# A change to a kernel

A Trainium2 kernel in Tile for eight cores. Each change is traced through the code before it is run; then its result is given, and at the end why.

## The inputs

From the reference program:

~~~python
kernel_name = 'mk_metaformer_d1_conv_nchw256_r4_f57372'
_drawn_inputs = setup_float32
def setup_float32(seed: int=0):
    np.random.seed(seed)
    _w = jnp.asarray
    def _rec_inputs():
        import jax
        import jax.numpy as jnp
        _gk = jax.random.key(0)
        x = -7.109e-05 + 0.9999 * jax.random.normal(jax.random.fold_in(_gk, 1), (16, 64, 32, 32), jnp.float32)
        return x
    x = _rec_inputs()
    def _L0_conv_setup():
        import jax, jax.numpy as jnp
        import numpy as np
        B, C, H, W_ = (16, 64, 32, 32)
        key = jax.random.key(0)
        k1, k2 = jax.random.split(key)
        x = jax.random.normal(k1, (B, C, H, W_), dtype=jnp.float32)
        Wm = jax.random.normal(k2, (C, C), dtype=jnp.float32) * (1.0 / np.sqrt(C))
        b = jnp.zeros((C,), dtype=jnp.float32)
        return {'x': x, 'W': Wm, 'b': b}
    _L0_conv_all = _L0_conv_setup()
    _L0_conv_in = {k: v for k, v in _L0_conv_all.items() if k in ('W', 'b')}
    del _L0_conv_all
    def _L0_ffn_setup():
        import math
        import jax, jax.numpy as jnp
        import numpy as np
        CAPACITY_FACTOR = 1.25
        key = jax.random.key(0)
        ks = jax.random.split(key, 5)
        B, L, D, F, E = (8, 2048, 64, 256, 8)
        h = jax.random.normal(ks[0], (B, L, D), dtype=jnp.float32)
        gate_w = jax.random.normal(ks[1], (D, E), dtype=jnp.float32) * 0.02
        gate_b = jnp.zeros((E,), dtype=jnp.float32)
        w1 = jax.random.normal(ks[2], (E, D, F), dtype=jnp.float32) * (1.0 / math.sqrt(D))
        b1 = jnp.zeros((E, F), dtype=jnp.float32)
        w2 = jax.random.normal(ks[3], (E, F, D), dtype=jnp.float32) * (1.0 / math.sqrt(F))
        b2 = jnp.zeros((E, D), dtype=jnp.float32)
        return {'h': h, 'gate_w': gate_w, 'gate_b': gate_b, 'w1': w1, 'b1': b1, 'w2': w2, 'b2': b2}
    _L0_ffn_all = _L0_ffn_setup()
    _L0_ffn_in = {k: v for k, v in _L0_ffn_all.items() if k in ('gate_w', 'gate_b', 'w1', 'b1', 'w2', 'b2')}
    del _L0_ffn_all
    return {'x': x, 'L0_conv_W': _L0_conv_in['W'], 'L0_conv_b': _L0_conv_in['b'], 'L0_ffn_gate_w': _L0_ffn_in['gate_w'], 'L0_ffn_gate_b': _L0_ffn_in['gate_b'], 'L0_ffn_w1': _L0_ffn_in['w1'], 'L0_ffn_b1': _L0_ffn_in['b1'], 'L0_ffn_w2': _L0_ffn_in['w2'], 'L0_ffn_b2': _L0_ffn_in['b2']}
def setup_float32(seed=0):
    import zlib
    import numpy as np
    out = dict(_drawn_inputs(seed))
    spreads = {'L0_conv_b': (0.0, 0.529),
     'L0_ffn_gate_b': (0.0, 0.1),
     'L0_ffn_b1': (0.0, 0.8),
     'L0_ffn_b2': (0.0, 0.8)}
    factors = {}
    for name, (base, spread) in spreads.items():
        noise = np.random.default_rng([zlib.crc32(name.encode()), seed]).standard_normal(out[name].shape)
        drawn = base * np.exp(spread * noise) if base else spread * noise
        out[name] = jnp.asarray(drawn.astype(out[name].dtype))
    for name, factor in factors.items():
        out[name] = (out[name] * factor).astype(out[name].dtype)
    return out
def setup_inputs():
    return {k: jnp.asarray(v).astype(jnp.bfloat16) for k, v in setup_float32(0).items()}
~~~

## The kernel

This version passes the check below. Lines that stand in the diff are not repeated here, as marked.

~~~python
import numpy as np
import ml_dtypes
from concourse import mybir, bass
from concourse.libnrt import (
    PhysicalAddress,
    get_dma_mask_from_physical,
    logical_to_physical_core_id,
)
CAP = 2560.0
def input_shard_spec():
    return {"x": (("core_a", "core_b", "hbm"), None, None, None)}
def _consts():
    I64 = np.eye(64)
    J64 = np.ones((64, 64))
    C = I64 - J64 / 64.0
    Z = np.zeros((64, 64))
    cm = np.block([[C, Z], [Z, C]])
    dup0 = np.block([[C, C], [Z, Z]])
    dup1 = np.block([[Z, Z], [C, C]])
    blk = np.block([[J64, Z], [Z, J64]]) / 64.0
    ident = np.eye(128)
    p = np.arange(128)
    tri = (p[:, None] < p[None, :]).astype(np.float64)
    s, e = p // 8, p % 8
    trs = ((s[:, None] < s[None, :]) & (e[:, None] == e[None, :])).astype(np.float64)
    etot = (e[:, None] == np.arange(8)[None, :]).astype(np.float64)
# ... lines 27 to 45 stand in the diff
    nc = tc.nc
    bf = mybir.dt.bfloat16
    f32 = mybir.dt.float32
    ALU = mybir.AluOpType
    ACT = mybir.ActivationFunctionType
    AX = mybir.AxisListType
    V, S, G, T = nc.vector, nc.scalar, nc.gpsimd, nc.tensor
    ca_np, cb_np, cf_np = _consts()
    ca_d = nc.inline_tensor(ca_np, name="ca")
    cb_d = nc.inline_tensor(cb_np, name="cb")
    cf_d = nc.inline_tensor(cf_np, name="cf")
    lt = np.zeros((8, 64), np.float32)
# ... lines 58 to 332 stand in the diff
~~~

## The check

Each version is built for the chip and then run in the instruction-level simulator with its race detector on. The run must end, and the outputs must be finite and agree with the reference within bounds. A version can fail by a data race, a semaphore race, a deadlock, NaN or inf, wrong values, a read of memory that it has not written, or a refusal by the build. The simulator fills memory that was never written with NaN and refuses most reads of bytes that still belong to an earlier tile. Tile gives a tile its slot at its first write; tiles of one tag take their slots in the order in which the code first writes them, while other ready work may be reordered; a deadlock over slots is found when the kernel is built.

## Change 1, to the kernel above

~~~diff
--- before.py
+++ after.py
@@ -27,19 +27,21 @@
     blk2 = np.zeros((128, 2))
     blk2[:64, 0] = 1 / 64.0
     blk2[64:, 1] = 1 / 64.0
-    Zb = np.zeros((64, 64))
-    sums = np.block([[Zb, I64, Zb], [Zb, I64, Zb]])
+    bm16 = np.zeros((128, 16))
+    bm16[:64, :8] = 1
+    bm16[64:, 8:] = 1
+    sums = np.block([[Z, I64, Z], [Z, I64, Z]])
     sel = np.zeros((128, 2, 4, 128))
     for b in range(2):
         for j in range(4):
             for l in range(2):
-                sel[b * 8 + 2 * j + l, b, j, l * 64:(l + 1) * 64] = 1.0
+                sel[l * 8 + j * 2 + b, b, j, l * 64:(l + 1) * 64] = 1.0
     sel = sel.reshape(128, 1024)
     ramp = np.tile(np.arange(8, 0, -1)[None, :], (128, 1))
     ones = np.ones((128, 1))
-    a = np.concatenate([cm, blk, dup0, dup1], axis=1)
-    b = np.concatenate([ident, blk2, ramp, ones, tri, trs, etot, sums, sel], axis=1)
-    f = np.concatenate([blk, cm], axis=1).astype(np.float32)
+    a = np.concatenate([cm, blk, ident, blk2, bm16, ramp, ones], axis=1)
+    b = np.concatenate([dup0, dup1, tri, trs, etot, sums, sel], axis=1)
+    f = np.concatenate([blk, cm, -64.0 * blk], axis=1).astype(np.float32)
     bf = ml_dtypes.bfloat16
     return a.astype(bf), b.astype(bf), f
 def kernel(tc, ins, outs):
@@ -58,275 +60,396 @@
     for r in range(8):
         lt[r, : 8 * r] = 1.0
     lt_d = nc.inline_tensor(lt, name="lt")
-    with tc.sbuf_pool(name="sbuf", bufs=1) as sb, tc.psum_pool(name="ps", bufs=1) as pp:
+    with (
+        tc.sbuf_pool(name="sbuf", bufs=1) as sb,
+        tc.psum_pool(name="ps", bufs=1) as pp,
+        tc.tile_pool(name="dr", bufs=1, space=bass.MemoryType.DRAM) as dr,
+    ):
         def tl(name, shape, dt=bf):
             return sb.tile(shape, dt, name=name)
-        x = tl("x", [128, 1024])
-        nc.sync.dma_start(out=x[:], in_=ins["x"][:, :, :, :].rearrange("b c h w -> (b c) (h w)"))
-        ca = tl("ca_sb", [128, 512])
-        nc.scalar.dma_start(out=ca[:], in_=ca_d[:, :])
-        cf = tl("cf_sb", [128, 256], f32)
-        nc.scalar.dma_start(out=cf[:], in_=cf_d[:, :])
-        NB = cb_np.shape[1]
-        cb = tl("cb_sb", [128, NB])
-        nc.scalar.dma_start(out=cb[:], in_=cb_d[:, :])
-        cm, blk, dup = ca[:, 0:128], ca[:, 128:256], ca[:, 256:512]
+        cnt = [0]
+        def bank(b, shape, dt=f32):
+            cnt[0] += 1
+            return pp.tile(shape, dt, name=f"b{b}_{cnt[0]}", offset=b * 2048)
+        ENG = mybir.EngineType
+        with tc.manual_schedule(engines={ENG.PE, ENG.Activation, ENG.DVE}):
+            _body(tc, ins, outs, tl, bank, dr, ca_d, cb_d, cf_d, lt_d, ca_np.shape[1], cb_np.shape[1])
+def _body(tc, ins, outs, tl, bank, dr, ca_d, cb_d, cf_d, lt_d, NA, NB):
+    nc = tc.nc
+    bf = mybir.dt.bfloat16
+    f32 = mybir.dt.float32
+    ALU = mybir.AluOpType
+    ACT = mybir.ActivationFunctionType
+    AX = mybir.AxisListType
+    V, S, G, T = nc.vector, nc.scalar, nc.gpsimd, nc.tensor
+    HS = (0, 1)
+    def mm(out, lhsT, rhs, start=True, stop=True):
+        T.matmul(out, lhsT, rhs, start=start, stop=stop)
+    def tt(out, in0, in1, op):
+        V.tensor_tensor(out=out, in0=in0, in1=in1, op=op)
+    xsrc = ins["x"][:, :, :, :].rearrange("b c h w -> (b c) (h w)")
+    x = [tl(f"x{h}", [128, 512]) for h in HS]
+    ca = tl("ca_sb", [128, NA])
+    cf = tl("cf_sb", [128, 384], f32)
+    cb = tl("cb_sb", [128, NB])
+    Wd = tl("Wd", [128, 2, 64])
+    gwd = tl("gwd", [128, 2, 8])
+    bb = tl("bb", [128, 1])
+    gbb = tl("gbb", [128, 8])
+    b1p = tl("b1p", [128, 512])
+    b2p = tl("b2p", [128, 128])
+    oti = [tl(f"oti{h}", [128, 512]) for h in HS]
+    w1 = tl("w1", [128, 4, 256])
+    w2 = tl("w2", [128, 2, 8, 64])
+    ltm = tl("ltm", [1, 64], f32)
+    W, gw = ins["L0_conv_W"], ins["L0_ffn_gate_w"]
+    cbv = ins["L0_conv_b"][:].rearrange("(c o) -> c o", o=1)
+    b1, b2 = ins["L0_ffn_b1"], ins["L0_ffn_b2"]
+    nc.scalar.dma_start(out=ca[:], in_=ca_d[:, :])
+    nc.sync.dma_start(out=x[0][:], in_=xsrc[:, 0:512])
+    S.preload_act_table_set("natural_log_exp_and_others")
+    for b in range(2):
+        nc.sync.dma_start(out=Wd[b * 64:b * 64 + 64], in_=W[:, :].unsqueeze(1).broadcast_to([64, 2, 64]))
+    nc.sync.dma_start(out=x[1][:], in_=xsrc[:, 512:1024])
+    nc.gpsimd.dma_start(out=cf[:], in_=cf_d[:, :])
+    for b in range(2):
+        nc.gpsimd.dma_start(out=bb[b * 64:b * 64 + 64], in_=cbv)
+    for b in range(2):
+        nc.sync.dma_start(out=gwd[b * 64:b * 64 + 64], in_=gw[:, :].unsqueeze(1).broadcast_to([64, 2, 8]))
+    nc.gpsimd.dma_start(out=gbb[:], in_=ins["L0_ffn_gate_b"][:].rearrange("(o e) -> o e", o=1).broadcast_to([128, 8]))
+    nc.sync.dma_start(out=cb[:], in_=cb_d[:, :])
+    G.memset(oti[0][:], 0.0)
+    G.memset(b1p[:], 0.0)
+    G.memset(b2p[:], 0.0)
+    G.memset(oti[1][:], 0.0)
+    nc.sync.dma_start(out=w1[:], in_=ins["L0_ffn_w1"][:, :, :].rearrange("(j l) c f -> (l c) j f", l=2))
+    for k in range(2):
+        nc.sync.dma_start(out=w2[:, k], in_=ins["L0_ffn_w2"][:, k * 128:(k + 1) * 128, :].rearrange("e f d -> f e d"))
+    for b in range(2):
+        nc.sync.dma_start(out=b1p[16 + 8 * b:24 + 8 * b, 256 * b:256 * b + 256], in_=b1[:, :])
+        nc.sync.dma_start(out=b2p[16 + 8 * b:24 + 8 * b, 64 * b:64 * b + 64], in_=b2[:, :])
+    pid = nc.sync.partition_id()
+    nc.sync.dma_start(out=ltm[:], in_=lt_d[bass.ds(pid, 1), :])
+    otd = [dr.tile([16, 512], bf, name=f"otd{h}") for h in HS]
+    def cutter(t):
         o = [0]
         def cut(n):
-            a = cb[:, o[0]:o[0] + n]
+            a = t[:, o[0]:o[0] + n]
             o[0] += n
             return a
-        ident, blk2, ramp, ones1, tri, trs, etot, sums, sel = [cut(n) for n in (128, 2, 8, 1, 128, 128, 8, 192, 1024)]
-        blkf, cmf = cf[:, 0:128], cf[:, 128:256]
-        Wb = tl("Wb", [128, 128])
-        G.memset(Wb[:], 0.0)
-        gwb = tl("gwb", [128, 16])
-        G.memset(gwb[:], 0.0)
-        b1p = tl("b1p", [128, 512])
-        G.memset(b1p[:], 0.0)
-        b2p = tl("b2p", [128, 128])
-        G.memset(b2p[:], 0.0)
-        oti = tl("oti", [128, 1024])
-        G.memset(oti[:], 0.0)
-        bb = tl("bb", [128, 1])
-        gbb = tl("gbb", [128, 8])
-        land = tl("land", [128, 8, 1024])
-        W = ins["L0_conv_W"]
-        nc.sync.dma_start(out=Wb[0:64, 0:64], in_=W[:, :])
-        nc.sync.dma_start(out=Wb[64:128, 64:128], in_=W[:, :])
-        gw = ins["L0_ffn_gate_w"]
-        nc.sync.dma_start(out=gwb[0:64, 0:8], in_=gw[:, :])
-        nc.sync.dma_start(out=gwb[64:128, 8:16], in_=gw[:, :])
-        cbv = ins["L0_conv_b"][:].rearrange("(c o) -> c o", o=1)
-        nc.sync.dma_start(out=bb[0:64, :], in_=cbv)
-        nc.sync.dma_start(out=bb[64:128, :], in_=cbv)
-        nc.sync.dma_start(out=gbb[:], in_=ins["L0_ffn_gate_b"][:].rearrange("(o e) -> o e", o=1).broadcast_to([128, 8]))
-        w1 = tl("w1", [128, 4, 256])
-        nc.sync.dma_start(out=w1[:], in_=ins["L0_ffn_w1"][:, :, :].rearrange("(j l) c f -> (l c) j f", l=2))
-        w2 = tl("w2", [128, 2, 8, 64])
-        for k in range(2):
-            nc.sync.dma_start(out=w2[:, k], in_=ins["L0_ffn_w2"][:, k * 128:(k + 1) * 128, :].rearrange("e f d -> f e d"))
-        b1 = ins["L0_ffn_b1"]
-        b2 = ins["L0_ffn_b2"]
+        return cut
+    cut = cutter(ca)
+    cm, blk, ident, blk2, bm16, ramp, ones1 = [cut(n) for n in (128, 128, 128, 2, 16, 8, 1)]
+    cut = cutter(cb)
+    dup0, dup1, tri, trs, etot, sums, sel = [cut(n) for n in (128, 128, 128, 128, 8, 192, 1024)]
+    dup = cb[:, 0:256]
+    cut = cutter(cf)
+    blkf, cmf, nbm = [cut(128) for _ in range(3)]
+    e6 = tl("e6", [128, 1], f32)
+    V.memset(e6[:], 1e-6)
+    e5 = tl("e5", [128, 1], f32)
+    V.memset(e5[:], 1e-5)
+    one = tl("one", [128, 1], f32)
+    V.memset(one[:], 1.0)
+    onesf = tl("onesf", [1, 128], f32)
+    V.memset(onesf[:], 1.0)
+    XC = [bank(h, [128, 512]) for h in HS]
+    sq = [tl(f"sq{h}", [128, 512]) for h in HS]
+    sq0 = tl("sq0s", [128, 1], f32)
+    xc0 = tl("xc0", [128, 1], f32)
+    mm(XC[0][:], cm, x[0][:])
+    S.activation(sq0[:], XC[0][:, 0:1], ACT.Square)
+    V.tensor_copy(out=xc0[:], in_=XC[0][:, 0:1])
+    pw = bank(7, [128, 128], bf)
+    T.transpose(pw[:], Wd[:].rearrange("p a c -> p (a c)"), ident)
+    WT = tl("WT", [128, 128], f32)
+    tt(WT[:], pw[:], nbm, ALU.mult)
+    v0 = bank(5, [128, 1])
+    mm(v0[:], blkf, sq0[:])
+    S.activation(sq[0][:], XC[0][:], ACT.Square)
+    nz = bank(4, [128, 1])
+    mm(nz[:], WT[:], xc0[:])
+    nb = tl("nb", [128, 1], f32)
+    V.tensor_scalar(out=nb[:], in0=bb[:], scalar1=-1.0, scalar2=None, op0=ALU.mult)
+    rs0 = tl("rs0", [128, 2], f32)
+    S.activation(rs0[:, 0:1], v0[:], ACT.Ln, bias=e6[:])
+    S.activation(rs0[:, 1:2], rs0[:, 0:1], ACT.Exp, scale=-0.5)
+    gg = tl("gg", [128, 3], f32)
+    S.activation(gg[:, 0:1], nz[:], ACT.Exp, scale=rs0[:, 1:2], bias=nb[:])
+    S.activation(gg[:, 1:2], gg[:, 0:1], ACT.Ln, bias=one[:])
+    S.activation(gg[:, 2:3], gg[:, 1:2], ACT.Exp, scale=-1.0)
+    g = gg[:, 2:3]
+    mm(XC[1][:], cm, x[1][:])
+    gwp = bank(6, [128, 16])
+    mm(gwp[:], cm, gwd[:].rearrange("p a e -> p (a e)"))
+    VB = [bank(2 + h, [128, 512]) for h in HS]
+    mm(VB[0][:], blk, sq[0][:])
+    gwc = tl("gwc", [128, 18], f32)
+    gwh = tl("gwh", [128, 2, 16])
+    gbf = tl("gbf", [128, 8], f32)
+    V.tensor_copy(out=gwc[:, 16:18], in_=blk2)
+    tt(gwc[:, 0:16], gwp[:], bm16, ALU.mult)
+    V.tensor_copy(out=gwh[:, 0], in_=gwc[:, 0:16])
+    tt(gwh[:, 1], gwc[:, 0:16], gwh[:, 0], ALU.subtract)
+    xtile = lambda t: x[t // 4][:, (t % 4) * 128:(t % 4 + 1) * 128]
+    stile = lambda t: sq[t // 4][:, (t % 4) * 128:(t % 4 + 1) * 128]
+    S.activation(sq[1][:], XC[1][:], ACT.Square)
+    TE = [bank(4 + h, [128, 4, 18]) for h in HS]
+    def te(h):
+        for t in range(4):
+            mm(TE[h][:, t, 0:16], xtile(4 * h + t), gwh[:, 0], True, False)
+            mm(TE[h][:, t, 0:16], xtile(4 * h + t), gwh[:, 1], False, True)
+            mm(TE[h][:, t, 16:18], stile(4 * h + t), blk2)
+    te(0)
+    GQ = tl("GQ", [128, 18], f32)
+    V.tensor_scalar(out=GQ[:], in0=gwc[:], scalar1=g, scalar2=None, op0=ALU.mult)
+    qp = bank(7, [128, 18])
+    mm(qp[:], cmf, GQ[:])
+    te(1)
+    mm(VB[1][:], blk, sq[1][:])
+    rsq = tl("rsq", [128, 4])
+    V.tensor_copy(out=rsq[:, 0:2], in_=GQ[:, 16:18])
+    V.tensor_scalar(out=rsq[:, 2:4], in0=GQ[:, 16:18], scalar1=g, scalar2=None, op0=ALU.mult)
+    gqh = tl("gqh", [128, 2, 18])
+    V.tensor_copy(out=gqh[:, 0], in_=qp[:])
+    tt(gqh[:, 1], qp[:], gqh[:, 0], ALU.subtract)
+    V.tensor_copy(out=gbf[:], in_=gbb[:])
+    gdup = tl("gdup", [128, 256])
+    V.tensor_scalar(out=gdup[:], in0=dup, scalar1=g, scalar2=None, op0=ALU.mult)
+    TL = [bank(6 + h, [128, 4, 22]) for h in HS]
+    for h in HS:
+        for t in range(4):
+            mm(TL[h][:, t, 0:18], xtile(4 * h + t), gqh[:, 0], True, False)
+            mm(TL[h][:, t, 0:18], xtile(4 * h + t), gqh[:, 1], False, True)
+            mm(TL[h][:, t, 18:22], stile(4 * h + t), rsq[:])
+    sm = lambda n, k=2, dt=f32: [tl(f"{n}{h}", [128, 4, k], dt) for h in HS]
+    r, lv, uu, w, lv2, r2, sq2, mx, pr = [sm(n) for n in ("r_", "lv", "uu", "w_", "lv2", "r2", "sq2", "mx", "pr")]
+    gm = sm("gm", 2, bf)
+    s8 = lambda n, dt=f32: [tl(f"{n}{h}", [128, 4, 2, 8], dt) for h in HS]
+    L, E_ = s8("L"), s8("E")
+    Gm = s8("Gm", bf)
+    OO = [tl(f"OO{h}", [128, 4, 32]) for h in HS]
+    OH = tl("OH", [128, 2, 8, 8])
+    bc = lambda a: a.unsqueeze(3).broadcast_to([128, 4, 2, 8])
+    f16 = lambda a: a.rearrange("p t b e -> p (t b) e")
+    ts = lambda h: slice(4 * h, 4 * h + 4)
+    lnv = [tl(f"lnv{h}", [128, 512], f32) for h in HS]
+    Rb = [tl(f"Rb{h}", [128, 512]) for h in HS]
+    t1 = [tl(f"t1{h}", [128, 512]) for h in HS]
+    for h in HS:
+        S.activation(lv[h][:], TE[h][:, :, 16:18], ACT.Ln, bias=e6[:])
+        S.activation(r[h][:], lv[h][:], ACT.Exp, scale=-0.5)
+    S.activation(lnv[0][:], VB[0][:], ACT.Ln, bias=e6[:])
+    S.activation(Rb[0][:], lnv[0][:], ACT.Exp, scale=-0.5)
+    for h in HS:
+        S.activation(uu[h][:], TL[h][:, :, 16:18], ACT.Square)
+    S.activation(lnv[1][:], VB[1][:], ACT.Ln, bias=e6[:])
+    for h in HS:
+        tt(L[h][:], TL[h][:, :, 0:16].rearrange("p t (b e) -> p t b e", b=2), bc(r[h][:]), ALU.mult)
+    for h in HS:
+        tt(w[h][:], TL[h][:, :, 20:22], uu[h][:], ALU.subtract)
+    for h in HS:
+        tt(w[h][:], w[h][:], r[h][:], ALU.mult)
+    for h in HS:
+        V.scalar_tensor_tensor(out=w[h][:], in0=TL[h][:, :, 18:20], scalar=2.0, in1=w[h][:], op0=ALU.mult, op1=ALU.add)
+    for h in HS:
+        tt(w[h][:], w[h][:], r[h][:], ALU.mult)
+    for h in HS:
+        tt(w[h][:], TE[h][:, :, 16:18], w[h][:], ALU.add)
+    for h in HS:
+        S.activation(lv2[h][:], w[h][:], ACT.Ln, bias=e5[:])
+    for h in HS:
+        S.activation(r2[h][:], lv2[h][:], ACT.Exp, scale=-0.5)
+    S.activation(Rb[1][:], lnv[1][:], ACT.Exp, scale=-0.5)
+    for h in HS:
+        S.activation(sq2[h][:], lv2[h][:], ACT.Exp, scale=0.5)
+    for h in HS:
+        tt(L[h][:], TE[h][:, :, 0:16].rearrange("p t (b e) -> p t b e", b=2), L[h][:], ALU.add)
+    tt(t1[0][:], XC[0][:], Rb[0][:], ALU.mult)
+    for h in HS:
+        tt(L[h][:], L[h][:], bc(r2[h][:]), ALU.mult)
+    for h in HS:
+        tt(f16(L[h][:]), f16(L[h][:]), gbf[:].unsqueeze(1).broadcast_to([128, 8, 8]), ALU.add)
+    for h in HS:
+        V.tensor_reduce(out=mx[h][:], in_=L[h][:], axis=AX.X, op=ALU.max)
+    for h in HS:
+        tt(L[h][:], L[h][:], bc(mx[h][:]), ALU.subtract)
+    for h in HS:
+        V.scalar_tensor_tensor(out=f16(Gm[h][:]), in0=f16(L[h][:]), scalar=0.0, in1=ramp.unsqueeze(1).broadcast_to([128, 8, 8]), op0=ALU.is_ge, op1=ALU.mult)
+    for h in HS:
+        V.tensor_reduce(out=gm[h][:], in_=Gm[h][:], axis=AX.X, op=ALU.max)
+    oh = lambda h: OH[:, :, ts(h)].rearrange("p b t e -> p t b e")
+    for h in HS:
+        tt(oh(h), Gm[h][:], bc(gm[h][:]), ALU.is_equal)
+    def oo(h):
+        for l in range(2):
+            V.tensor_copy(
+                out=OO[h][:, :, 8 * l:8 * l + 8].rearrange("p t (j b) -> p t b j", b=2),
+                in_=oh(h).rearrange("p t b (j l) -> p t b j l", l=2)[:, :, :, :, l])
+        tt(OO[h][:, :, 16:32].rearrange("p t (b e) -> p t b e", b=2), oh(h), bc(sq2[h][:]), ALU.mult)
+    oo(0)
+    hdt = [tl(f"hd{h}", [128, 2, 2, 256]) for h in HS]
+    hd = [hdt[q // 2][:, q % 2].rearrange("p b t -> p (b t)") for q in range(4)]
+    qs = lambda q: slice((q % 2) * 256, (q % 2) * 256 + 256)
+    HB = (2, 3, 0, 1)
+    def mkhd(h):
+        hp = [bank(HB[2 * h + b], [128, 512]) for b in range(2)]
         for b in range(2):
-            nc.sync.dma_start(out=b1p[16 + 8 * b:24 + 8 * b, 256 * b:256 * b + 256], in_=b1[:, :])
-            nc.sync.dma_start(out=b2p[16 + 8 * b:24 + 8 * b, 64 * b:64 * b + 64], in_=b2[:, :])
-        pid = nc.sync.partition_id()
-        ltm = tl("ltm", [1, 64], f32)
-        nc.sync.dma_start(out=ltm[:], in_=lt_d[bass.ds(pid, 1), :])
-        PA = pp.tile([128, 2, 512], f32, name="PA")
-        PB = pp.tile([128, 2, 512], f32, name="PB")
-        PC = pp.tile([128, 2, 512], f32, name="PC")
-        PM = pp.tile([128, 512], f32, name="PM")
-        PY = pp.tile([128, 512], f32, name="PY")
-        e6 = tl("e6", [128, 1], f32)
-        V.memset(e6[:], 1e-6)
-        e5 = tl("e5", [128, 1], f32)
-        V.memset(e5[:], 1e-5)
-        def mm(out, lhsT, rhs, start=True, stop=True):
-            T.matmul(out, lhsT, rhs, start=start, stop=stop)
-        pw = PY[:].bitcast(bf)[:, 0:128]
-        T.transpose(pw, Wb[:], ident)
-        WT = tl("WT", [128, 128], f32)
-        V.tensor_copy(out=WT[:], in_=pw)
-        nb = tl("nb", [128, 1], f32)
-        V.tensor_scalar(out=nb[:], in0=bb[:], scalar1=-1.0, scalar2=None, op0=ALU.mult)
-        gbf = tl("gbf", [128, 8], f32)
-        V.tensor_copy(out=gbf[:], in_=gbb[:])
-        mm(PY[:, 128:144], cm, gwb[:])
-        gwc = tl("gwc", [128, 18], f32)
-        V.tensor_copy(out=gwc[:, 0:16], in_=PY[:, 128:144])
-        V.tensor_copy(out=gwc[:, 16:18], in_=blk2)
-        gwh = tl("gwh", [128, 2, 16])
-        V.tensor_copy(out=gwh[:, 0], in_=gwc[:, 0:16])
-        V.tensor_tensor(out=gwh[:, 1], in0=gwc[:, 0:16], in1=gwh[:, 0], op=ALU.subtract)
-        sq = tl("sq", [128, 1024])
-        Rb = tl("Rb", [128, 1024])
-        lnv = tl("lnv", [128, 1024], f32)
-        xc0 = tl("xc0", [128, 1], f32)
-        sq0 = tl("sq0", [128, 1], f32)
-        for h in range(2):
-            mm(PA[:, h], cm, x[:, h * 512:(h + 1) * 512])
-        V.tensor_copy(out=xc0[:], in_=PA[:, 0, 0:1])
-        V.tensor_tensor(out=sq0[:], in0=xc0[:], in1=xc0[:], op=ALU.mult)
-        mm(PY[:, 200:201], blkf, sq0[:])
-        S.activation(sq[:], PA[:].rearrange("p a b -> p (a b)"), ACT.Square)
-        rs0 = tl("rs0", [128, 2], f32)
-        S.activation(rs0[:, 0:1], PY[:, 200:201], ACT.Ln, bias=e6[:])
-        S.activation(rs0[:, 1:2], rs0[:, 0:1], ACT.Exp, scale=-0.5)
-        xn0 = tl("xn0", [128, 1], f32)
-        V.tensor_tensor(out=xn0[:], in0=xc0[:], in1=rs0[:, 1:2], op=ALU.mult)
-        mm(PY[:, 201:202], WT[:], xn0[:])
-        gg = tl("gg", [128, 2], f32)
-        S.activation(gg[:, 0:1], PY[:, 201:202], ACT.Exp, scale=-1.0, bias=nb[:])
-        V.tensor_scalar(out=gg[:, 0:1], in0=gg[:, 0:1], scalar1=1.0, scalar2=None, op0=ALU.add)
-        V.reciprocal(out=gg[:, 1:2], in_=gg[:, 0:1])
-        g = gg[:, 1:2]
-        for h in range(2):
-            mm(PB[:, h], blk, sq[:, h * 512:(h + 1) * 512])
-        S.activation(lnv[:], PB[:].rearrange("p a b -> p (a b)"), ACT.Ln, bias=e6[:])
-        S.activation(Rb[:], lnv[:], ACT.Exp, scale=-0.5)
-        GQ = tl("GQ", [128, 18], f32)
-        V.tensor_scalar(out=GQ[:], in0=gwc[:], scalar1=g, scalar2=None, op0=ALU.mult)
-        mm(PY[:, 208:226], cmf, GQ[:])
-        gqh = tl("gqh", [128, 2, 18])
-        V.tensor_copy(out=gqh[:, 0], in_=PY[:, 208:226])
-        V.tensor_tensor(out=gqh[:, 1], in0=PY[:, 208:226], in1=gqh[:, 0], op=ALU.subtract)
-        rsq = tl("rsq", [128, 6])
-        V.tensor_copy(out=rsq[:, 0:2], in_=blk2)
-        V.tensor_copy(out=rsq[:, 2:4], in_=GQ[:, 16:18])
-        V.tensor_scalar(out=rsq[:, 4:6], in0=GQ[:, 16:18], scalar1=g, scalar2=None, op0=ALU.mult)
-        gdup = tl("gdup", [128, 256])
-        V.tensor_scalar(out=gdup[:], in0=dup, scalar1=g, scalar2=None, op0=ALU.mult)
-        TM = PM[:, 0:320].rearrange("p (t k) -> p t k", t=8)
-        for t in range(8):
-            xt = x[:, t * 128:(t + 1) * 128]
-            st = sq[:, t * 128:(t + 1) * 128]
-            mm(TM[:, t, 0:16], xt, gwh[:, 0], True, False)
-            mm(TM[:, t, 0:16], xt, gwh[:, 1], False, True)
-            mm(TM[:, t, 16:34], xt, gqh[:, 0], True, False)
-            mm(TM[:, t, 16:34], xt, gqh[:, 1], False, True)
-            mm(TM[:, t, 34:40], st, rsq[:])
-        t1 = tl("t1", [128, 1024])
-        V.tensor_tensor(out=t1[:], in0=PA[:].rearrange("p a b -> p (a b)"), in1=Rb[:], op=ALU.mult)
-        sm = lambda n, k=2: tl(n, [128, 8, k], f32)
-        lv, r, uu, w, var2, lv2, r2, sq2 = [sm(n) for n in ("lv", "r_", "uu", "w_", "var2", "lv2", "r2", "sq2")]
-        S.activation(lv[:], TM[:, :, 34:36], ACT.Ln, bias=e6[:])
-        S.activation(r[:], lv[:], ACT.Exp, scale=-0.5)
-        S.activation(uu[:], TM[:, :, 32:34], ACT.Square)
-        V.tensor_tensor(out=w[:], in0=TM[:, :, 38:40], in1=uu[:], op=ALU.subtract)
-        V.tensor_tensor(out=w[:], in0=w[:], in1=r[:], op=ALU.mult)
-        V.scalar_tensor_tensor(out=w[:], in0=TM[:, :, 36:38], scalar=2.0, in1=w[:], op0=ALU.mult, op1=ALU.add)
-        V.tensor_tensor(out=w[:], in0=w[:], in1=r[:], op=ALU.mult)
-        V.tensor_tensor(out=var2[:], in0=TM[:, :, 34:36], in1=w[:], op=ALU.add)
-        V.tensor_scalar(out=var2[:], in0=var2[:], scalar1=0.0, scalar2=None, op0=ALU.max)
-        S.activation(lv2[:], var2[:], ACT.Ln, bias=e5[:])
-        S.activation(r2[:], lv2[:], ACT.Exp, scale=-0.5)
-        S.activation(sq2[:], lv2[:], ACT.Exp, scale=0.5)
-        L = tl("L", [128, 8, 2, 8], f32)
-        bc = lambda a: a.unsqueeze(3).broadcast_to([128, 8, 2, 8])
-        V.tensor_tensor(out=L[:], in0=TM[:, :, 16:32].rearrange("p t (b e) -> p t b e", b=2), in1=bc(r[:]), op=ALU.mult)
-        V.tensor_tensor(out=L[:], in0=TM[:, :, 0:16].rearrange("p t (b e) -> p t b e", b=2), in1=L[:], op=ALU.add)
-        V.tensor_tensor(out=L[:], in0=L[:], in1=bc(r2[:]), op=ALU.mult)
-        V.tensor_tensor(out=L[:], in0=L[:], in1=gbf[:].unsqueeze(1).unsqueeze(1).broadcast_to([128, 8, 2, 8]), op=ALU.add)
-        mx = sm("mx")
-        V.tensor_reduce(out=mx[:], in_=L[:], axis=AX.X, op=ALU.max)
-        V.tensor_tensor(out=L[:], in0=L[:], in1=bc(mx[:]), op=ALU.subtract)
-        Gm = tl("Gm", [128, 8, 2, 8])
-        f16 = lambda a: a.rearrange("p t b e -> p (t b) e")
-        V.scalar_tensor_tensor(out=f16(Gm[:]), in0=f16(L[:]), scalar=0.0, in1=ramp.unsqueeze(1).broadcast_to([128, 16, 8]), op0=ALU.is_ge, op1=ALU.mult)
-        gm = tl("gm", [128, 8, 2])
-        V.tensor_reduce(out=gm[:], in_=Gm[:], axis=AX.X, op=ALU.max)
-        OH = tl("OH", [128, 2, 8, 8])
-        OO = tl("OO", [128, 8, 2, 16])
-        f8 = lambda a: a.rearrange("p b e -> p (b e)").rearrange("p (b e) -> p b e", b=2)
-        o0 = OO[:, :, 0].rearrange("p t (b e) -> p t b e", b=2)
-        o1 = OO[:, :, 1].rearrange("p t (b e) -> p t b e", b=2)
-        V.tensor_tensor(out=o0, in0=Gm[:], in1=bc(gm[:]), op=ALU.is_equal)
-        V.tensor_tensor(out=o1, in0=o0, in1=bc(sq2[:]), op=ALU.mult)
-        V.tensor_copy(out=OH[:].rearrange("p b t e -> p t b e"), in_=o0)
-        E = tl("E", [128, 8, 2, 8], f32)
-        S.activation(E[:], L[:], ACT.Exp)
-        pr = sm("pr")
-        V.tensor_reduce(out=pr[:], in_=E[:], axis=AX.X, op=ALU.add)
-        V.reciprocal(out=pr[:], in_=pr[:])
-        V.tensor_tensor(out=pr[:], in0=pr[:], in1=r2[:], op=ALU.mult)
-        hd = [tl(f"hd{b}", [128, 1024]) for b in range(2)]
-        for b, P in ((0, PB), (1, PC)):
-            for h in range(2):
-                cs = slice(h * 512, (h + 1) * 512)
-                mm(P[:, h], dup[:, b * 128:(b + 1) * 128], x[:, cs], True, False)
-                mm(P[:, h], gdup[:, b * 128:(b + 1) * 128], t1[:, cs], False, True)
-            S.activation(hd[b][:], P[:].rearrange("p a b -> p (a b)"), ACT.Copy)
-        x1 = tl("x1", [128, 1024], f32)
-        V.scalar_tensor_tensor(out=x1[:], in0=t1[:], scalar=g, in1=x[:], op0=ALU.mult, op1=ALU.add)
-        pot = PY[:].bitcast(bf)
-        for t in range(8):
-            T.transpose(pot[0:32, t * 128:(t + 1) * 128], OO[:, t].rearrange("p b e -> p (b e)"), ident)
-        V.tensor_copy(out=oti[0:32, :], in_=pot[0:32, :])
-        OHf = OH[:].rearrange("p b t e -> p (b t e)")
-        csb = tl("csb", [128, 1])
-        mm(PM[:, 320:321], OHf, ones1)
-        V.tensor_copy(out=csb[:], in_=PM[:, 320:321])
-        csB = csb[:].broadcast_to([128, 128])
-        mm(PM[:, 321:329], csB, etot)
-        pay = tl("pay", [1, 8], f32)
-        V.tensor_copy(out=pay[:], in_=PM[0:1, 321:329])
-        every = tl("every", [1, 8, 8], f32)
-        out_sb = tl("out_sb", [128, 1024])
-        rk = tl("rk", [128, 128], f32)
-        mm(PM[:, 0:128], tri, OHf, True, False)
-        mm(PM[:, 0:128], csB, trs, False, True)
-        V.tensor_copy(out=rk[:], in_=PM[:, 0:128])
-        with tc.collective(replica_groups=[list(range(8))], shared_outs=[every[:], land[:]], sems=3) as cc:
-            cc.remote_dma_broadcast_einops(every[:], pay[:], remote_sem=cc.sems[0], repeat="R p f -> S p R f")
-            cc.wait_inc(cc.sems[0], 16, acquire=[every[:]])
-            masked = tl("masked", [1, 8, 8], f32)
-            V.tensor_tensor(out=masked[:], in0=every[:], in1=ltm[:].rearrange("p (r e) -> p r e", r=8), op=ALU.mult)
-            base = tl("base", [1, 8], f32)
-            V.tensor_reduce(out=base[:], in_=masked[:].rearrange("p r e -> p e r"), axis=AX.X, op=ALU.add)
-            onesf = tl("onesf", [1, 128], f32)
-            V.memset(onesf[:], 1.0)
-            mm(PM[:, 0:8], onesf[:], base[:])
-            V.tensor_tensor(out=rk[:].rearrange("p (s e) -> p s e", e=8), in0=PM[:, 0:8].unsqueeze(1).broadcast_to([128, 16, 8]), in1=rk[:].rearrange("p (s e) -> p s e", e=8), op=ALU.add)
-            V.tensor_tensor(out=rk[:], in0=rk[:], in1=OHf, op=ALU.mult)
-            pos = tl("pos", [128, 16], f32)
-            V.tensor_reduce(out=pos[:], in_=rk[:].rearrange("p (s e) -> p s e", e=8), axis=AX.X, op=ALU.add)
-            pk = tl("pk", [128, 2, 8])
-            V.scalar_tensor_tensor(out=pk[:], in0=pos[:].rearrange("p (b t) -> p b t", b=2), scalar=CAP, in1=pr[:].rearrange("p t b -> p b t"), op0=ALU.is_lt, op1=ALU.mult)
-            pkx = tl("pkx", [128, 8, 2, 64])
-            G.tensor_copy(out=pkx[:], in_=pk[:].rearrange("p b t -> p t b").unsqueeze(3).broadcast_to([128, 8, 2, 64]))
-            pkc = tl("pkc", [128, 1024])
-            for h in range(2):
-                for t in range(4):
-                    tt = h * 4 + t
-                    mm(PM[:, t * 128:(t + 1) * 128], pkx[:, tt].rearrange("p b d -> p (b d)"), ident)
-                S.activation(pkc[:, h * 512:(h + 1) * 512], PM[:], ACT.Copy)
-            M = [[tl(f"M{b}{h}", [128, 4, 512]) for h in range(2)] for b in range(2)]
-            xt_ = tl("xt_", [128, 4, 512])
-            hm = tl("hm", [128, 2, 512])
-            ym = tl("ym", [128, 4, 512])
-            tmp = tl("tmp", [128, 512], f32)
-            for h in range(2):
-                cs = slice(h * 512, (h + 1) * 512)
-                for b in range(2):
-                    Mt = M[b][h]
-                    for j in range(4):
-                        mm(PM[:], sel[:, (b * 4 + j) * 128:(b * 4 + j + 1) * 128], oti[:, cs])
-                        S.activation(Mt[:, j], PM[:], ACT.Copy)
-                    V.tensor_tensor(out=xt_[:], in0=Mt[:], in1=hd[b][:, cs].unsqueeze(1).broadcast_to([128, 4, 512]), op=ALU.mult)
-                    for f in range(2):
-                        for j in range(4):
-                            mm(PA[:, f], w1[:, j, f * 128:(f + 1) * 128], xt_[:, j], j == 0, False)
-                        mm(PA[:, f], b1p[:, b * 256 + f * 128:b * 256 + (f + 1) * 128], oti[:, cs], False, True)
-                        S.activation(hm[:, f], PA[:, f], ACT.Relu)
-                    for q, P in ((0, PB), (1, PC)):
-                        for jj in range(2):
-                            j = 2 * q + jj
-                            for k in range(2):
-                                mm(P[:, jj], w2[:, k, 2 * j:2 * j + 2, :].rearrange("p e d -> p (e d)"), hm[:, k], k == 0, k == 1)
-                        V.tensor_tensor(out=ym[:, 2 * q:2 * q + 2], in0=P[:], in1=Mt[:, 2 * q:2 * q + 2], op=ALU.mult)
-                    for j in range(4):
-                        mm(PY[:], sums[:, 64 - 64 * b:192 - 64 * b], ym[:, j], b == 0 and j == 0, False)
-                mm(PY[:], b2p[:], oti[:, cs], False, True)
-                V.tensor_tensor(out=tmp[:], in0=PY[:], in1=pkc[:, cs], op=ALU.mult)
-                V.tensor_tensor(out=out_sb[:, cs], in0=tmp[:], in1=x1[:, cs], op=ALU.add)
+            mm(hp[b][:], dup[:, b * 128:(b + 1) * 128], x[h][:], True, False)
+        for b in range(2):
+            mm(hp[b][:], gdup[:, b * 128:(b + 1) * 128], t1[h][:], False, True)
+        for b in range(2):
+            S.activation(hdt[h][:, :, b], hp[b][:].rearrange("p (q t) -> p q t", q=2), ACT.Copy)
+    mkhd(0)
+    M = [tl(f"M{q}", [128, 4, 512]) for q in range(4)]
+    xm = [tl(f"xm{i}", [128, 4, 512]) for i in range(2)]
+    pot = [bank(6 + h, [32, 512], bf) for h in HS]
+    def mkot(h):
+        for t in range(4):
+            T.transpose(pot[h][:, t * 128:(t + 1) * 128], OO[h][:, t], ident)
+        if h == 0:
+            V.tensor_copy(out=oti[h][0:32, :], in_=pot[h][:])
+        else:
+            S.activation(oti[h][0:32, :], pot[h][:], ACT.Copy)
+        nc.sync.dma_start(out=otd[h][:, :], in_=oti[h][0:16, :])
+    mkot(0)
+    pm = [bank(2 + j, [128, 2, 256]) for j in range(4)]
+    for j in range(4):
+        for b in range(2):
+            mm(pm[j][:, b], sel[:, (b * 4 + j) * 128:(b * 4 + j + 1) * 128], oti[0][:, 0:256])
+    fl = lambda a: a[:].rearrange("p a b -> p (a b)")
+    tt(xm[0][:, 0], fl(pm[0]), hd[0], ALU.mult)
+    for j in (1, 2, 3, 0):
+        S.activation(M[0][:, j], fl(pm[j]), ACT.Copy)
+        if j:
+            tt(xm[0][:, j], M[0][:, j], hd[0], ALU.mult)
+    oo(1)
+    tt(t1[1][:], XC[1][:], Rb[1][:], ALU.mult)
+    mkot(1)
+    mkhd(1)
+    for q in range(1, 4):
+        for l in range(2):
+            src = otd[q // 2][8 * l:8 * l + 8, qs(q)]
+            nc.sync.dma_start(
+                out=M[q][l * 64:(l + 1) * 64].rearrange("p j (b t) -> p (j b) t", b=2),
+                in_=src.unsqueeze(0).broadcast_to([64, 8, 256]))
+    x1 = [tl(f"x1{h}", [128, 512], f32) for h in HS]
+    for h in HS:
+        G.scalar_tensor_tensor(out=x1[h][:], in0=t1[h][:], scalar=g, in1=x[h][:], op0=ALU.mult, op1=ALU.add)
+    hm = [[tl(f"hm{i}{f}", [128, 512]) for f in range(2)] for i in range(2)]
+    ym = [[tl(f"ym{i}{k}", [128, 2, 512]) for k in range(2)] for i in range(2)]
+    tmp = [tl(f"tmp{i}", [128, 256], f32) for i in range(2)]
+    land = tl("land", [128, 8, 1024])
+    pkc = [tl(f"pkc{h}", [128, 512]) for h in HS]
+    def ffn_x(q):
+        tt(xm[q % 2][:], M[q][:], hd[q].unsqueeze(1).broadcast_to([128, 4, 512]), ALU.mult)
+    def ffn_a(q):
+        i = q % 2
+        for f in range(2):
+            z = bank(f, [128, 512])
+            for j in range(4):
+                mm(z[:], w1[:, j, f * 128:(f + 1) * 128], xm[i][:, j], j == 0, False)
+            for b in range(2):
+                mm(z[:, b * 256:(b + 1) * 256], b1p[:, b * 256 + f * 128:b * 256 + (f + 1) * 128], oti[q // 2][:, qs(q)], False, b == 1)
+            S.activation(hm[i][f][:], z[:], ACT.Relu)
+    def ffn_b(q):
+        i = q % 2
+        for k2 in range(2):
+            y = bank(2 + 2 * k2, [128, 2, 512])
+            for k in range(2):
+                for jj in range(2):
+                    j = 2 * k2 + jj
+                    mm(y[:, jj], w2[:, k, 2 * j:2 * j + 2, :].rearrange("p e d -> p (e d)"), hm[i][k][:], k == 0, k == 1)
+            tt(ym[i][k2][:], y[:], M[q][:, 2 * k2:2 * k2 + 2], ALU.mult)
+    def ffn_c(q):
+        i = q % 2
+        py = bank(7, [128, 256])
+        mm(py[:], b2p[:], oti[q // 2][:, qs(q)], True, False)
+        for k2 in range(2):
+            for b in range(2):
+                for jj in range(2):
+                    mm(py[:], sums[:, 64 - 64 * b:192 - 64 * b], ym[i][k2][:, jj, b * 256:(b + 1) * 256], False, k2 == 1 and jj == 1 and b == 1)
+        tt(tmp[i][:], py[:], pkc[q // 2][:, qs(q)], ALU.mult)
+        tt(land[:, 0, q * 256:(q + 1) * 256], tmp[i][:], x1[q // 2][:, qs(q)], ALU.add)
+    ffn_a(0)
+    OHf = OH[:].rearrange("p b t e -> p (b t e)")
+    csb = tl("csb", [128, 1])
+    csp = bank(6, [128, 1])
+    mm(csp[:], OHf, ones1)
+    V.tensor_copy(out=csb[:], in_=csp[:])
+    csB = csb[:].broadcast_to([128, 128])
+    tp = bank(6, [128, 8])
+    mm(tp[:], csB, etot)
+    pay = tl("pay", [1, 8], f32)
+    V.tensor_copy(out=pay[:], in_=tp[0:1, :])
+    every = tl("every", [1, 8, 8], f32)
+    rk = tl("rk", [128, 128], f32)
+    rkp = bank(6, [128, 128])
+    mm(rkp[:], tri, OHf, True, False)
+    mm(rkp[:], csB, trs, False, True)
+    V.tensor_copy(out=rk[:], in_=rkp[:])
+    for h in HS:
+        S.activation(E_[h][:], L[h][:], ACT.Exp)
+        V.tensor_reduce(out=pr[h][:], in_=E_[h][:], axis=AX.X, op=ALU.add)
+    for h in HS:
+        V.reciprocal(out=pr[h][:], in_=pr[h][:])
+    for h in HS:
+        tt(pr[h][:], pr[h][:], r2[h][:], ALU.mult)
+    ffn_x(1)
+    ffn_a(1)
+    ffn_b(0)
+    ffn_x(2)
+    with tc.collective(replica_groups=[list(range(8))], shared_outs=[every[:], land[:]], sems=5) as cc:
+        cc.remote_dma_broadcast_einops(every[:], pay[:], remote_sem=cc.sems[0], repeat="R p f -> S p R f")
+        cc.wait_inc(cc.sems[0], 16, acquire=[every[:]])
+        masked = tl("masked", [1, 8, 8], f32)
+        tt(masked[:], every[:], ltm[:].rearrange("p (r e) -> p r e", r=8), ALU.mult)
+        base = tl("base", [1, 8], f32)
+        V.tensor_reduce(out=base[:], in_=masked[:].rearrange("p r e -> p e r"), axis=AX.X, op=ALU.add)
+        ffn_a(2)
+        bp = bank(6, [128, 8])
+        mm(bp[:], onesf[:], base[:])
+        rk3 = rk[:].rearrange("p (s e) -> p s e", e=8)
+        tt(rk3, bp[:].unsqueeze(1).broadcast_to([128, 16, 8]), rk3, ALU.add)
+        tt(rk[:], rk[:], OHf, ALU.mult)
+        pos = tl("pos", [128, 16], f32)
+        V.tensor_reduce(out=pos[:], in_=rk3, axis=AX.X, op=ALU.add)
+        pkx = tl("pkx", [128, 8, 2, 64])
+        for h in HS:
+            pk = tl(f"pk{h}", [128, 4, 2])
+            V.scalar_tensor_tensor(out=pk[:], in0=pos[:].rearrange("p (b t) -> p t b", b=2)[:, ts(h)], scalar=CAP, in1=pr[h][:], op0=ALU.is_lt, op1=ALU.mult)
+            G.tensor_copy(out=pkx[:, ts(h)], in_=pk[:].unsqueeze(3).broadcast_to([128, 4, 2, 64]))
+        ffn_b(1)
+        for h in HS:
+            pkp = bank(6, [128, 512])
+            for t in range(4):
+                mm(pkp[:, t * 128:(t + 1) * 128], pkx[:, 4 * h + t].rearrange("p b d -> p (b d)"), ident)
+            S.activation(pkc[h][:], pkp[:], ACT.Copy)
+        ffn_c(0)
+        def ship(q):
+            cs = slice(q * 256, (q + 1) * 256)
             for arm in tc.SwitchCoreId([mybir.EngineType.Pool, mybir.EngineType.SP], n=128):
                 rank = arm.logical % 8
-                root = logical_to_physical_core_id(arm.logical - rank, arm.node_id_4, trn_type="TRN2")
-                mask = lambda rr: get_dma_mask_from_physical(
-                    logical_to_physical_core_id(arm.logical - rank + rr, arm.node_id_4, trn_type="TRN2"), root)
+                phys = lambda rr: logical_to_physical_core_id(arm.logical - rank + rr, arm.node_id_4, trn_type="TRN2")
+                root = phys(0)
+                mask = lambda rr: get_dma_mask_from_physical(phys(rr), root)
                 if rank:
                     pa = PhysicalAddress.from_phys(root, node_id=arm.node_id_4)
-                    for h in range(2):
-                        cs = slice(h * 512, (h + 1) * 512)
-                        cc.remote_dma(land[:, rank, cs], out_sb[:, cs], remote_sem=cc.sems[1 + h], pid=pa.pnc, routing_id=pa.rid, dma_engine_mask=mask(rank))
+                    cc.remote_dma(land[:, rank, cs], land[:, 0, cs], remote_sem=cc.sems[1 + q], pid=pa.pnc, routing_id=pa.rid, dma_engine_mask=mask(rank))
                 else:
                     cc.wait_entry_barrier(synchronizes=[land[:]])
-                    oo = outs[0][:, :, :, :].rearrange("(r b) c h w -> (b c) r (h w)", b=2)
+                    od = outs[0][:, :, :, :].rearrange("(r b) c h w -> (b c) r (h w)", b=2)
                     tot = sum(bin(mask(rr)).count("1") for rr in range(1, 8))
-                    for h in range(2):
-                        cs = slice(h * 512, (h + 1) * 512)
-                        nc.sync.dma_start(out=oo[:, 0, cs], in_=out_sb[:, cs])
-                        cc.wait_inc(cc.sems[1 + h], tot, acquire=[land[:]])
-                        nc.sync.dma_start(out=oo[:, 1:8, cs], in_=land[:, 1:8, cs])
+                    cc.wait_inc(cc.sems[1 + q], tot, acquire=[land[:]])
+                    nc.sync.dma_start(out=od[:, :, cs], in_=land[:, :, cs])
+        ffn_x(3)
+        ffn_a(3)
+        ffn_b(2)
+        ship(0)
+        ffn_c(1)
+        ship(1)
+        ffn_b(3)
+        ffn_c(2)
+        ship(2)
+        ffn_c(3)
+        ship(3)
~~~

### Trace

1. Hunks in diff order.
 - `_consts`: `bm16` added, `sel` row index changed, columns redistributed between `a`, `b`, `f`.
 - Kernel head: a DRAM pool `dr`, a `bank` helper pinning PSUM tiles at `b * 2048`, `manual_schedule` on PE, Activation and DVE.
 - Loads: `Wd`, `gwd` replace zero-padded `Wb`, `gwb`; per-half `x`, `oti`.
 - Gate and statistics: `TE`, `TL` in banks 4 to 7; sigmoid through Ln and Exp; the clamp on `var2` goes.
 - One-hot: `OO` layout, `otd` bounce through DRAM, `M[q]`.
 - FFN in four quarters with `xm`, `hm`, `ym` by `q % 2`.
 - Shipping: `land[:, 0]` replaces `out_sb`, five semaphores, four `SwitchCoreId` blocks.

2. Do the constant cuts match? `ca`: 128+128+128+2+16+8+1 = 411, in the order cm, blk, ident, blk2, bm16, ramp, ones, as concatenated. `cb`: 128+128+128+128+8+192+1024, with `dup = cb[:, 0:256]`. `cf` is 3 × 128 = 384, as allocated. All agree.

3. Is the conv gate the same number? `Wd` holds W twice per row half. Its transpose has W[o,c] at ((a c),(b o)), and `nbm` = -64·blk is -1 where a = b and 0 elsewhere. So `nz` = -W·xc0, and `Exp(scale=rs0, bias=nb)` gives exp(-(z+b)); Ln with bias 1 and Exp with scale -1 give 1/(1+exp(-z-b)). The operands `blkf`, `sq0`, `WT`, `xc0` are all f32. `pw` is the only PSUM input of its multiply.

4. `gwp` = cm applied to `gwd`, masked by `bm16`, equals the former block-diagonal product. `GQ[:, 16:18]` is g·blk2. `TL` columns 18:20 are g·var, 20:22 are g²·var, and 16:18 are the mean of g·xc before squaring. The sequence on `w` gives var + 2r·gvar + r²(g²var − u²). Could this go negative without the clamp and send Ln to NaN? It is the variance of xc(1+g·r), near or above 1 for these unit-normal inputs, and bf16 rounding is far smaller. It stays positive.

5. Accumulation bits. Each `te` trip does 0:16 start, 0:16 add, then 16:18 start. A start clears the bits over the whole bank, as the Trainium skill states for PSUM, but the 0:16 sum is already complete, so nothing later adds to it. `mkhd` opens b=0 and b=1 in different banks. `ffn_b` opens jj=0 and jj=1 in the two banks of `y` (2048 bytes each). In `ffn_a` the first j starts all 512 columns, and the two `b1p` halves add. In `ffn_c` one start covers 256 columns and eight products follow. No open group is cleared.

6. Does any pinned bank get a new tile before the old one's last access in program order? That could hang under manual order.
 - Bank 0: XC0 (last read `t1[0]`), hp of half 1, z. Bank 1: XC1 (last read `t1[1]`, before `mkhd(1)`), hp, z.
 - Banks 2, 3: VB (read by both `lnv`), hp of half 0, pm, y. Banks 4, 5: nz and v0, TE (last read `tt(L, TE, L)`), pm, y.
 - Bank 6: gwp, TL0, pot0, csp, tp, rkp, bp, pkp, pkp. Bank 7: pw, qp, TL1, pot1, py.
 
 In the first case of bank 7, `WT` reads pw before qp is written, and `gqh` reads qp before TL1. In the last, `tmp` reads each py before the next `ffn_c`. Every last access precedes the next first write.

7. Could one engine's order wait on a later instruction? PE at `te(0)` needs `gwh`, which DVE makes after `nb`, all earlier lines. PE at `pkp` needs `pkx` from Pool, which needs `pk` on DVE, earlier. ACT at `pot[1]` needs `mkot(1)`, earlier. Every edge points backwards.

8. Same-bank reads by ACT and DVE, for example: `XC[0]` by Square and `xc0`, `pm[0]` by `tt` and Copy. The skill says that read against read collides as well. Tile orders any same-bank pair of two engines within one tensor, so these are serialised.

9. One-hot layout. `OO` column is 8l+2j+b; `sel` row is l*8+j*2+b: agree. For q=1, l=1: rows 8:16 of `otd[0]`, columns 256:512, enumerate (j b) and land at `M[1]` partitions 64:128 in "(j b) t", stride 256. `hd[q]` is (b t) of the same quarter. For q=3 the source is `otd[1]` columns 256:512. Who writes `otd` first? `mkot(0)` and `mkot(1)`, both before the loop; it is a Tile DRAM tile, so the read waits for the write's completion. Columns 16:32 are (b e), matching `b1p` rows 16+8b.

10. Double use of buffers. `xm[0]`: `ffn_a(0)` reads, then `ffn_x(2)` writes. `xm[1]`: `ffn_a(1)`, then `ffn_x(3)`. `hm[0]`: `ffn_b(0)` precedes `ffn_a(2)`; `hm[1]`: `ffn_b(1)` precedes `ffn_a(3)`. `ym[0]`: `ffn_c(0)` precedes `ffn_b(2)`; `ym[1]`: `ffn_c(1)` precedes `ffn_b(3)`. Right values at each quarter.

11. New Pool work: `G.scalar_tensor_tensor` has SBUF operands only (`t1`, `x`, `g`), so the no-PSUM rule is kept. The skill does not say whether Pool has this exact instruction; some risk remains. The `x1` result is read in `ffn_c`, after it.

12. Rank and routing weights. `pos` index b*8+t viewed as "p t b" and cut by `ts(h)` matches `pr[h]` [128,4,2]. `pkx` is filled for both halves before `pkp`. `pkc[h]` is written before `ffn_c(0)`.

13. Shipping. Peers write root's `land[:, rank, cs]`, rank 1 to 7; root's DVE writes `land[:, 0, cs]`. Disjoint slots. Peers send from their own slot 0, which nobody writes remotely. Root's output DMA of chunk 0 runs after `cc.wait_inc(cc.sems[1], tot, ...)`, while chunk 1 arrives at other columns. Semaphores 1 to 4 each carry one chunk, so no increment serves two waits. `sems=5` covers index 4.

14. Can the whole-`land` acquire hang the root? It may hold `ffn_c(1)`'s DVE write until chunk 0 has come. Peers' chunk 0 needs nothing from root beyond the entry barrier and the earlier count exchange, so no cycle closes. `wait_entry_barrier` is now reached four times by the root instead of once. Its implementation is not printed; if its wait were consumed on first use, the second ship would stall. The printed lines show no such clearing.

15. Output shape: `od[:, :, cs]` is [128, 8, 256], as is `land[:, :, cs]`; q=3 ends at 1024.

16. Weighing: no certain fault was found. The riskiest new access is the DVE write of `land[:, 0]` inside a shared tile with repeated barriers; the distinct `rank` slots and per-chunk `cc.sems[1 + q]` close it. The forecast is a pass, with a hang at the repeated entry barrier or a build refusal as the remaining doubts.

Verdict before the run: it passes the check (chance of passing: 77 in 100).

### Result

The version was refused by the build.

~~~text
ValueError: I-417: Engine Pool is invalid for TensorScalarPtr instruction. Must be DVE. A scalar_tensor_tensor runs only on the Vector engine (DVE), and the compiler refuses the program. Use nc.vector.scalar_tensor_tensor
~~~

## Trying a fix

The message says that engine Pool is invalid for a `TensorScalarPtr` instruction, that `scalar_tensor_tensor` runs only on the Vector engine, and that `nc.vector.scalar_tensor_tensor` is the legal form. Change 1 moved the `x1` residual from `V` to `G`: in the `for h in HS` loop it calls `G.scalar_tensor_tensor` with the pointer scalar `g`. Step 11 checked only that its operands lie in SBUF and left the instruction itself as a risk; being clear of PSUM does not make it legal on Pool. A repair has to compute the same (t1 * g) + x. Changing the engine on this line does so and keeps the two half tiles. The other printed `scalar_tensor_tensor` calls already use `V`; the remaining `G` calls are `memset`, `tensor_copy` and DMAs.

~~~diff
--- before.py
+++ after.py
@@ -336,5 +336,5 @@
     x1 = [tl(f"x1{h}", [128, 512], f32) for h in HS]
     for h in HS:
-        G.scalar_tensor_tensor(out=x1[h][:], in0=t1[h][:], scalar=g, in1=x[h][:], op0=ALU.mult, op1=ALU.add)
+        V.scalar_tensor_tensor(out=x1[h][:], in0=t1[h][:], scalar=g, in1=x[h][:], op0=ALU.mult, op1=ALU.add)
     hm = [[tl(f"hm{i}{f}", [128, 512]) for f in range(2)] for i in range(2)]
     ym = [[tl(f"ym{i}{k}", [128, 2, 512]) for k in range(2)] for i in range(2)]
~~~

Both `x1` instructions now go to DVE, the engine the message names. In DVE's manual order they stand after both `t1` writes and `g`, and before the `ffn_c` reads, so no edge points forward. No tile, bank or count changes. The build had stopped before any run, so a fault in the four shipping blocks, such as the repeated `wait_entry_barrier` or the accesses to shared `land`, may still show. That doubt outweighs any risk from the patch. Chance of passing: 66 in 100.

The patched version passed the check.

The run confirms that moving `x1` to DVE clears the refusal and that no second fault stops this check; the patched version was not run on a chip. The patch cures the fault: the same fused arithmetic is issued to an engine that accepts it. It gives up one part of the change, Pool computing `x1` beside DVE's work. The printed lines show no second place to mend.

## Why change 1 failed

The rule that decides the case is that an engine has to support the instruction itself, whatever memory its operands lie in. It comes from the build's message, which leaves `scalar_tensor_tensor` to DVE alone. Before the change the line began `V.scalar_tensor_tensor(out=x1[:], in0=t1[:], scalar=g, ...`, so the same arithmetic stood on an accepted engine.

On a chip. The build refuses this version, so no program exists and nothing reaches a chip.

The trace in hindsight. Step 11 reached the right line and settled it by the wrong rule. That the operands lie in SBUF keeps the no-PSUM rule, but memory legality was taken for instruction legality, and support for the instruction was left as "some risk". The diff itself showed the cue: the removed `x1` line is on `V`, as is every other printed use of that form. Elsewhere the only compute instructions that the printed code names for Pool are `memset` and `tensor_copy`, so no printed line supported the new pairing. Step 16 then put the riskiest access elsewhere.

Step 14 is right that the acquire may hold the `land` write of `ffn_c(1)`. By default `wait_inc` only declares a count and executes nothing itself; this core's later reads and writes of `land` wait for that count. Its finding of no cycle stands in the patched version, which keeps those lines and the repeated `wait_entry_barrier`.

Step 6 speaks of "the first case of bank 7", although its list gives no such case; the order it states for `pw`, `qp` and `TL1` is right.

To carry over. When a change moves an instruction to another engine, check that this engine accepts that very instruction, apart from whether it can reach the operands' memory. For `scalar_tensor_tensor`, the build accepts DVE and refuses Pool.
